# A change to a kernel

A Trainium2 kernel in Tile. Each change is traced through the code before it is run; then its result is given, and at the end why.

## The inputs

From the reference program:

~~~python
kernel_name = 'mk_pixart_seq_d2_seqx_r4_bf32a9'
~~~

The reference program's inputs, by name, type and shape:

~~~text
x: float32 [8, 512, 256]
cond_1024: float32 [8, 256]
ctx_768: float32 [8, 64, 192]
L0_xcond_adaln_w: float32 [2304, 256]
L0_xcond_adaln_b: float32 [2304]
L0_xcond_qn_w: float32 [16]
L0_xcond_qn_b: float32 [16]
L0_xcond_kn_w: float32 [16]
L0_xcond_kn_b: float32 [16]
L0_xcond_ca_in_w: float32 [768, 256]
L0_xcond_ca_in_b: float32 [768]
L0_xcond_ca_out_w: float32 [256, 256]
L0_xcond_ca_out_b: float32 [256]
L0_xcond_cond_w: float32 [256, 192]
L0_xcond_cond_b: float32 [256]
L0_xcond_w1: float32 [1024, 256]
L0_xcond_w3: float32 [1024, 256]
L0_xcond_w2: float32 [256, 1024]
L1_xcond_ln1_w: float32 [256]
L1_xcond_ln1_b: float32 [256]
L1_xcond_g1_w: float32 [256, 256]
L1_xcond_g1_b: float32 [256]
L1_xcond_b1_w: float32 [256, 256]
L1_xcond_b1_b: float32 [256]
L1_xcond_ln2_w: float32 [256]
L1_xcond_ln2_b: float32 [256]
L1_xcond_g2_w: float32 [256, 256]
L1_xcond_g2_b: float32 [256]
L1_xcond_b2_w: float32 [256, 256]
L1_xcond_b2_b: float32 [256]
L1_xcond_sa_wq: float32 [256, 1024]
L1_xcond_sa_wkv: float32 [256, 2048]
L1_xcond_sa_wo: float32 [1024, 256]
L1_xcond_sa_bo: float32 [256]
L1_xcond_ca_lnc_w: float32 [192]
L1_xcond_ca_lnc_b: float32 [192]
L1_xcond_ca_wq: float32 [256, 1024]
L1_xcond_ca_wkv: float32 [192, 2048]
L1_xcond_ca_wo: float32 [1024, 256]
L1_xcond_ca_bo: float32 [256]
L1_xcond_ff_w1: float32 [256, 1024]
L1_xcond_ff_b1: float32 [1024]
L1_xcond_ff_w2: float32 [1024, 256]
L1_xcond_ff_b2: float32 [256]
~~~

## The kernel

This version passes the check below. Parts that the changes do not touch are left out, as marked.

~~~python
from contextlib import ExitStack
import numpy as np
import concourse.bass as bass
import concourse.tile as tile
from concourse import mybir
from concourse.masks import make_identity
from concourse._compat import with_exitstack
F32 = mybir.dt.float32
I32 = mybir.dt.int32
AF = mybir.ActivationFunctionType
ALU = mybir.AluOpType
AX = mybir.AxisListType
ENG = mybir.EngineType
B, N, D, H, T, CD, FF = 8, 512, 256, 16, 64, 192, 1024
P = 128
NT = N // P
EPS0, EPS1 = 1e-6, 1e-5
HD0, HD1 = D // H, 64
DX = D + HD0
NPAIR = H // 2
_COLS = {}
_n = 0
for _name, _w in (("qw", 1), ("qb", 1), ("kw", 1), ("kb", 1), ("bq", 2), ("bk", 2), ("condb", 2),
                  ("ln1w", 2), ("ln1b", 2), ("ln2w", 2), ("ln2b", 2), ("lncw", 2), ("lncb", 2),
                  ("ffb1", 8), ("mask", 8), ("parity", 2)):
    _COLS[_name] = (_n, _n + _w)
    _n += _w
NCOL = _n
_ROWS = {n: (i * D, (i + 1) * D) for i, n in enumerate(("bv", "cab0", "sabo", "cabo", "ffb2"))}
SH_SA, SC_SA, G_SA, SH_CA, SC_CA, G_CA, SH_FF, SC_FF, G_FF = (i * D for i in range(9))
BOUND = 1e18
class Block:
    def __init__(self, scores, values):
        self.scores, self.values = scores, values
        self.before, self.after = [], []
def run_blocks(blocks, beside=None):
    beside = dict(beside or {})
    for fn in beside.pop(-1, []):
        fn()
    early, late = {}, {}
    for i, bl in enumerate(blocks):
        for lead, fn in bl.before:
            early.setdefault(max(i - lead, 0), []).append(fn)
        for lag, fn in bl.after:
            late.setdefault(i + 1 + lag, []).append(fn)
    i = 0
    while i <= len(blocks) or any(k >= i for k in (*late, *beside)):
        for fn in early.get(i, []):
            fn()
        if i < len(blocks):
            for fn in blocks[i].scores:
                fn()
        if 1 <= i <= len(blocks):
            for fn in blocks[i - 1].values:
                fn()
        for fn in (*late.get(i, []), *beside.get(i, [])):
            fn()
        i += 1
def fast_path(ctx: ExitStack, tc: tile.TileContext, a: dict, out: bass.AP):
    nc = tc.nc
    const = ctx.enter_context(tc.tile_pool(name="const", bufs=1))
    xpool = ctx.enter_context(tc.tile_pool(name="xpool", bufs=1))
    small = ctx.enter_context(tc.tile_pool(name="small", bufs=4))
    dram = ctx.enter_context(tc.tile_pool(name="dram", bufs=2, space=bass.MemoryType.DRAM))
    psum = ctx.enter_context(tc.tile_pool(name="psum", bufs=2, space=bass.MemoryType.PSUM))
# ... lines 66 to 71 left out
        return psum.tile([P, 512], F32, tag="D", name="ps_D", bufs=1)
    def bank_x():
        turns[0] += 1
        n = turns[0] % (2 + len(extra))
        if n < len(extra):
            return extra[n]()
        return psum.tile([P, 512], F32, tag="X", name="ps_X", bufs=2)
    extra.append(bank_d)
    def mm(o, lhsT, rhs, start=True, stop=True):
        nc.tensor.matmul(o, lhsT, rhs, start=start, stop=stop)
    ident = const.tile([P, P], F32, name="ident")
    make_identity(nc, ident)
    ones = const.tile([1, P], F32, name="ones")
    nc.gpsimd.memset(ones, 1.0)
    mhalf = const.tile([P, 64], F32, name="mhalf")
    nc.gpsimd.memset(mhalf, -0.5)
    cols = const.tile([P, NCOL], F32, name="cols")
# ... lines 89 to 91 left out
    chk = const.tile([P, 2, 128], F32, name="chk")
    nc.vector.memset(chk, 1.0)
# ... lines 94 to 97 left out
    def col(name):
        lo, hi = _COLS[name]
        return cols[:, lo:hi]
    def row(name):
        lo, hi = _ROWS[name]
        return rows[:, lo:hi]
    checks = [0]
    def check(src):
        c = checks[0]
        checks[0] += 1
        for i, op in enumerate((ALU.max, ALU.min)):
            nc.vector.tensor_reduce(chk[:, i, c : c + 1], src, AX.X, op)
    xs = [xpool.tile([P, NT, D], F32, name=f"x{b}") for b in range(B)]
    def load_x(b):
        nc.sync.dma_start(xs[b], a["x"][b].rearrange("(t p) d -> p t d", p=P))
    def load_w(name, place, p=P):
        w = wpool.tile([P, 2048], F32, tag=f"w{place}", name=f"w_{name}", bufs=1)
        k = a[name].shape[0] // p
# ... lines 116 to 127 left out
    def rstd_of(var, n, eps):
        r = small.tile([P, 64], F32, tag="rstd", name="rstd")
        nc.vector.tensor_scalar_add(r[:, :n], var, eps)
        nc.gpsimd.tensor_tensor(r[:, :n], r[:, :n], mhalf[:, :n], ALU.pow)
        return r
    def layernorm(dst, src, eps, parts=NT, width=D):
        st = small.tile([P, NT, 6], F32, tag="st", name="st")
        mv = small.tile([P, NT, 2], F32, tag="mv", name="mv")
        for t in range(parts):
            nc.vector.bn_stats(st[:, t, :], src[:, t, :])
            nc.vector.bn_aggr(mv[:, t, :], st[:, t, :])
        r = rstd_of(mv[:, :parts, 1], parts, eps)
        for t in range(parts):
            nc.vector.tensor_scalar(dst[:, t, :width], src[:, t, :], mv[:, t, 0:1], r[:, t : t + 1],
                                    ALU.subtract, ALU.mult)
    l0 = ctx.enter_context(ExitStack())
    keep0 = l0.enter_context(tc.tile_pool(name="keep0", bufs=1))
    modT = keep0.tile([P, 8, B], F32, name="modT")
    w_q0 = keep0.tile([P, 2, D], F32, name="w_q0")
    w_o0 = keep0.tile([P, 2, D], F32, name="w_o0")
    kb0 = keep0.tile([P, 2, B, 2, T], F32, name="kb0")
    vb0 = keep0.tile([P, B, NPAIR, 2, HD0], F32, name="vb0")
    qk_cols = keep0.tile([P, 2], F32, name="qk_cols")
    modd = dram.tile([B, 9 * D], F32, name="modd")
    sa0 = l0.enter_context(ExitStack())
    wk = sa0.enter_context(tc.tile_pool(name="sa0", bufs=2, side="right"))
    hs = [wk.tile([P, NT, H, 32], F32, name=f"h{i}", bufs=1) for i in range(2)]
# ... lines 155 to 245 stand in the diff
            mm(ps[:, :D], kvT[:, kc, t * P : (t + 1) * P], wv0[:, kc, :], kc == 0, kc == 1)
        pv = ps[:, :D].rearrange("p (h e d) -> p h e d", e=2, d=HD0)
        bv = row("bv").rearrange("p (h e d) -> p h e d", e=2, d=HD0)
        for i in range(2):
            r = slice(T * i, T * i + T)
# ... lines 251 to 261 stand in the diff
                                        ALU.add, ALU.mult)
                nc.vector.tensor_scalar(bm[:, k, :], gbT[:, lo + k, :], 1.0, col(wb)[:, k : k + 1],
                                        ALU.add, ALU.mult)
                nc.vector.tensor_tensor(bm[:, k, :], bm[:, k, :], gbT[:, lo + 2 + k, :], ALU.add)
    ctx_z = sp.tile([P, 4, CD], F32, name="ctx_z")
    def context1():
        for k in range(2):
            ps = bank_x()
            for t in range(4):
                nc.tensor.transpose(ps[:96, t * P : (t + 1) * P], ctx_z[:, t, k * 96 : (k + 1) * 96], ident)
            nc.vector.tensor_scalar(ctxzT[:, k, :], ps[:96, :], col("lncw")[:96, k : k + 1],
                                    col("lncb")[:96, k : k + 1], ALU.mult, ALU.add)
    def spread(dst, b, lo, n):
        nc.sync.dma_start(dst, modd[b : b + 1, lo : lo + n].to_broadcast([P, n]))
    def transposed(pool, z, b, am, bm, bufs=2):
        hT = pool.tile([P, 2, N], F32, tag="hT", name="hT", bufs=bufs)
        for k in range(2):
            ps = bank_x()
            for t in range(NT):
                nc.tensor.transpose(ps[:, t * P : (t + 1) * P], z[:, t, k * P : (k + 1) * P], ident)
            nc.scalar.activation(hT[:, k, :], ps, AF.Identity, bias=bm[:, k, b : b + 1], scale=am[:, k, b : b + 1])
        return hT
    def normed(pool, b, eps):
        z = pool.tile([P, NT, D], F32, tag="z", name="z", bufs=1)
        layernorm(z, xs[b], eps)
        return z
    def add_row(b, r):
        nc.gpsimd.tensor_tensor(xs[b], xs[b], r[:, None, :].to_broadcast([P, NT, D]), ALU.add)
# ... lines 290 to 293 left out
        ps = bank_x()
# ... lines 295 to 297 left out
    def add_to(b):
        def take(qp, ps):
            x = xs[b][:, 2 * qp : 2 * qp + 2, :]
            nc.vector.tensor_tensor(x, ps, x, ALU.add)
        return take
    def add_gated(pool, b, gate):
        def take(qp, ps):
            tmp = pool.tile([P, 2, D], F32, tag="tmp", name="tmp", bufs=1)
            nc.vector.tensor_tensor(tmp, ps, gate[:, None, :].to_broadcast([P, 2, D]), ALU.mult)
            x = xs[b][:, 2 * qp : 2 * qp + 2, :]
            nc.vector.tensor_tensor(x, x, tmp, ALU.add)
        return take
    def flat(d):
        v = d.rearrange({2: "h n -> (h n)", 3: "j e n -> (j e n)"}[len(d.shape)])
        return v.rearrange("(p i) -> p i", p=P)
    blocks = []
    beside = {}
    def at(i, fn):
        beside.setdefault(max(i, -1), []).append(fn)
    CYCLE = H + 2
    X0, X1 = 9, 13
# ... lines 319 to 367 stand in the diff
            lo = c * P + par * HD0
            for t in range(NT):
                nc.tensor.transpose(ps[:, t * P : (t + 1) * P], s["z"][:, t, lo : lo + P], ident)
            q = wk.tile([P, N], F32, tag="q", name="q", bufs=2)
            k = wk.tile([P, N], F32, tag="k", name="k", bufs=2)
            nc.scalar.activation(q, ps, AF.Identity, bias=qk_cols[:, 1:2], scale=qk_cols[:, 0:1])
            nc.vector.tensor_scalar(k, ps, col("kw"), col("kb"), ALU.mult, ALU.add)
            s[g] = (q, k)
        def block(g, kt):
            c, par = divmod(g, 2)
            pr = {}
            def score():
                q, k = s[g]
                pss = [bank_s() for _ in range(2)]
                for j in range(4):
                    r = slice(32 * j, 32 * j + HD0)
                    mm(pss[j // 2][:, j % 2, :], k[r, kt * P : (kt + 1) * P], q[r, :])
                for u in range(2):
                    pr[u] = wk.tile([P, 2, N], F32, tag="p", name="p", bufs=4)
                    nc.scalar.activation(pr[u], pss[u], AF.Exp, scale=HD0 ** -0.5)
            def value():
                if kt == 0:
                    s["o", g] = bank_o()
                for j in range(4):
                    mm(s["o", g][32 * j : 32 * j + 32, :], s["h"][:, kt, 8 * c + 2 * j + par, :], pr[j // 2][:, j % 2, :],
# ... lines 393 to 398 left out
        def group_back(g):
            c, par = divmod(g, 2)
# ... lines 401 to 403 left out
            for t in range(NT):
                nc.tensor.transpose(ps[:, t * P : (t + 1) * P], s["oT", g][:, t * P : (t + 1) * P], ident)
            o = s["attn"][:, :, c * P : (c + 1) * P].rearrange("p t (j e d) -> p t j e d", j=4, e=2)[:, :, :, par, :]
            i = ps.rearrange("p (t j e) -> p t j e", t=NT, j=4)
            inv = small.tile([P, NT, 4], F32, tag="inv", name="inv")
            den = small.tile([P, NT, 4], F32, tag="den", name="den")
            nc.vector.tensor_copy(den, i[:, :, :, HD0])
            nc.vector.reciprocal(inv, den)
            nc.vector.tensor_tensor(o, i[:, :, :, 0:HD0], inv[:, :, :, None].to_broadcast([P, NT, 4, HD0]), ALU.mult)
            check(inv.rearrange("p t j -> p (t j)"))
            if g == 3:
                at_, x = s["attn"], xs[b]
                gate = s["bc"][:, None, 2 * D : 3 * D].to_broadcast([P, NT, D])
                nc.gpsimd.tensor_tensor(at_, at_, gate, ALU.mult)
                nc.gpsimd.tensor_tensor(x, x, at_, ALU.add)
        n = 0
        for g in range(4):
            for kt in range(NT):
                while n in (X0, X1):
                    n += 1
                i = base + n
# ... lines 425 to 441 stand in the diff
                            at(i - 4, lambda c=c: head_scale(c))
                if kt == 0:
                    at(i - 2, lambda g=g: queries_keys(g))
                if kt == NT - 1:
                    at(i + 1, lambda g=g: group_end(g))
                    at(i + 2, lambda g=g: group_back(g))
                n += 1
    def batch2(b):
        s = {}
        base = CYCLE * (b + 1)
        def prepare():
            s["gate"] = gate = wk2.tile([P, D], F32, tag="gate", name="gate", bufs=3)
            spread(gate, b, G_CA, D)
            s["z"] = normed(wk2, b, EPS0)
            gb = wk2.tile([P, D], F32, tag="gb", name="gb", bufs=1)
            nc.gpsimd.tensor_tensor(gb, gate, row("cab0"), ALU.mult)
            add_row(b, gb)
        def turn():
            s["hT"] = transposed(wk2, s["z"], b, modT[:, 2:4, :], modT[:, 0:2, :])
        def queries(c):
# ... lines 462 to 465 left out
            nc.vector.tensor_scalar_add(q, ps, col("bq")[:, c : c + 1])
        def block(c):
            def score():
                pss = [bank_s() for _ in range(2)]
                for j in range(4):
                    r = slice(32 * j, 32 * j + 32)
                    mm(pss[j // 2][:, j % 2, :], kb0[r, c, b, :, :].rearrange("p e t -> p (e t)"), s[c][r, :])
                for u in range(2):
                    s["p", c, u] = p = wk.tile([P, 2, N], F32, tag="p", name="p", bufs=4)
                    nc.scalar.activation(p, pss[u], AF.Exp, scale=HD0 ** -0.5)
            def value():
                o = bank_x()
                for j in range(4):
                    mm(o[32 * j : 32 * j + 32, :], vb0[:, b, 4 * c + j, :, :].rearrange("p e d -> p (e d)"),
# ... lines 480 to 493 left out
        def inverse(c):
# ... lines 495 to 500 left out
            nc.sync.dma_start(rb, rd.rearrange("j e n -> (j e) n")[:, None, :].to_broadcast([8, HD0, N]))
# ... lines 502 to 507 left out
        for c, n in enumerate((X0, X1)):
            blocks[base + n] = block(c)
            at(base + n + 3, lambda c=c: inverse(c))
            at(base + n + 5, lambda c=c: scaled(c))
        for qp in range(2):
            at(base + CYCLE + 1 + qp, lambda qp=qp: project_out(qp, lambda k: s["oT", k], w_o0, 2,
                                                            add_gated(wk2, b, s["gate"])))
    def batch3(b):
        s = {}
        base = CYCLE * (b + 2) + (3 if b in (B - 3, B - 2) else 0)
        def prepare():
            s["gate"] = gate = wk3.tile([P, D], F32, tag="gate3", name="gate3")
            spread(gate, b, G_FF, D)
            s["z"] = normed(wk2, b, EPS0)
        def turn():
            s["hT"] = transposed(wk2, s["z"], b, modT[:, 6:8, :], modT[:, 4:6, :])
        def up(f):
            if f == 0:
                s["hid"] = wk3.tile([P, 8, N], F32, tag="hid", name="hid", bufs=1)
            fs = slice(f * P, (f + 1) * P)
# ... lines 528 to 534 left out
            nc.scalar.activation(t, pss[0], AF.Tanh, scale=0.5)
            nc.vector.scalar_tensor_tensor(t, t, 1.0, pss[0], ALU.add, ALU.mult)
            nc.vector.tensor_tensor(s["hid"][:, f, :], pss[1], t, ALU.mult)
        def down(t):
            qp, j = divmod(t, 2)
            if j == 0:
                s["ps"] = bank_x()
            project_tile(s["ps"], j, lambda k: s["hid"][:, k, :], w_2, 8, t)
            if j == 1:
                add_gated(wk2, b, s["gate"])(qp, s["ps"].rearrange("p (j d) -> p j d", j=2))
        at(base + 5, prepare)
        at(base + 7, turn)
        for f in range(8):
            at(base + 8 + f, lambda f=f: up(f))
        for t in range(4):
            at(base + 16 + t, lambda t=t: down(t))
    blocks = [Block([], []) for _ in range(CYCLE * (B + 2))]
# ... lines 552 to 565 stand in the diff
        t1 = wk.tile([P, N], F32, tag="t1", name="t1")
        t2 = wk.tile([P, N], F32, tag="t2", name="t2")
        t1, t2 = (t[:, :].rearrange("p (j n) -> p j n", n=shape[-1]) for t in (t1, t2))
        nc.vector.tensor_tensor(t1, ps, c.to_broadcast(shape), ALU.mult)
        for i in range(2):
            src, d = slice(64 * i, 64 * i + 64), slice(64 - 64 * i, 128 - 64 * i)
            nc.vector.tensor_tensor(t2[d], ps[src], sn[src].to_broadcast([64, *shape[1:]]), ALU.mult)
        nc.gpsimd.tensor_tensor(dst, t1, t2, ALU.add)
    kv1_stack = ExitStack()
    kv1 = {}
    def open_keys1():
        kv1["pool"] = pool = kv1_stack.enter_context(tc.tile_pool(name="kv1", bufs=2))
        kv1["w"] = w = pool.tile([96, 2, H * HD1], F32, name="w_ck", bufs=1)
        load_k(w, a["ca_wk2"], 96)
        for n in ("rope_c", "rope_s2"):
            kv1[n] = t = pool.tile([P, T], F32, name=f"t_{n}", bufs=1)
            nc.sync.dma_start(t, a[n][:, 0:T])
    def keys1(p):
# ... lines 584 to 593 stand in the diff
        nonlocal wk2
        sp_stack.close()
        wk2 = l0.enter_context(tc.tile_pool(name="ca0", bufs=2))
        open_keys1()
    def open_ff():
        nonlocal wk3, w_1, w_3, w_2
        kv1_stack.close()
        wk3 = l0.enter_context(tc.tile_pool(name="ff0", bufs=2))
        w_1, w_3, w_2 = (wk3.tile([P, k, n // k], F32, tag=name, name=name, bufs=1)
                         for name, k, n in (("w_1", 2, 2048), ("w_3", 2, 2048), ("w_2", 8, 2048)))
        for w, name in ((w_1, "w1T"), (w_3, "w3T"), (w_2, "w2T")):
            load_k(w, a[name])
    def open_block1():
        nonlocal wpool, nk, rope_c, rope_s, w_sq, w_sk, w_sv, w_so
        sa0.close()
        wpool = ctx.enter_context(tc.tile_pool(name="wpool", bufs=5, side="right"))
        nk = ctx.enter_context(tc.tile_pool(name="nk", bufs=1, side="right"))
        rope_c, rope_s = load_table("rope_c", "c"), load_table("rope_s4", "s")
        w_sq = load_w("sa_wq4", 0)
        w_sk = load_w("sa_wk4", 1)
        w_sv = load_w("sa_wv", 2)
        w_so = load_w("sa_wo", 3)
    def first_norm():
        nonlocal ready
        ready = normed(nk, 0, EPS1)
        add_row(0, row("sabo"))
    def first_turn():
        nonlocal ready
        ready = transposed(nk, ready, 0, a1, b1, 1)
# ... lines 623 to 637 stand in the diff
    kvs = []
    def kv_first():
        w = wpool.tile([P, 2, NPAIR, 2, T], F32, tag="w4", name="kv", bufs=1)
        kvs.append((w[:, 0], w[:, 1]))
        return kvs[0]
    def load_kb(b):
        for i in range(4):
            r = slice(32 * i, 32 * i + 32)
            nc.sync.dma_start(kvs[b % 2][0][r, :, i % 2, :], k_d[r, :, b, :])
    def load_vb(b):
        for e in range(2):
            r = slice(64 * e, 64 * e + 64)
# ... lines 650 to 654 left out
        ps = bank_x()
# ... lines 656 to 660 left out
    with tc.tile_pool(name="ph4", bufs=2) as wk:
        NG = H // 4
# ... lines 663 to 665 left out
        def last(slot, fn):
            steps.setdefault(slot, []).append(fn)
        def batch4(b):
            s = {}
            base = 2 * NG * b
            def rows_():
                s["z"] = normed(nk, b, EPS1)
# ... lines 673 to 675 left out
            def values(half, ts):
                if ts[0] == 0:
                    s["v", half] = wk.tile([P, NT, 512], F32, tag="v", name="v")
                for t in ts:
                    ps = bank_x()
                    for k in range(2):
                        mm(ps, s["hT"][:, k, t * P : (t + 1) * P], w_sv[:, k, half * 512 : (half + 1) * 512],
                           k == 0, k == 1)
                    nc.scalar.copy(s["v", half][:, t, :], ps)
            def turned(g, w, tag, pss=None):
                even, odd = pss or (bank_x(), bank_x())
                for e, ps in enumerate((even, odd)):
# ... lines 688 to 694 left out
                nc.gpsimd.tensor_tensor(r[0], ec, os, ALU.subtract)
# ... lines 696 to 700 left out
            def score(g, kt):
                pss = [bank_s() for _ in range(2)]
                for e in range(2):
                    for j in range(4):
                        r = slice(32 * j, 32 * j + 32)
                        mm(pss[j // 2][:, j % 2, :], s["k", g][e][r, kt * P : (kt + 1) * P], s["q", g][e][r, :],
                           e == 0, e == 1)
                for u in range(2):
                    s["p", g, kt, u] = pr = wk.tile([P, 2, N], F32, tag="p", name="p", bufs=6)
                    nc.scalar.activation(pr, pss[u], AF.Exp, scale=HD1 ** -0.5)
# ... lines 711 to 754 left out
            def inverse_back(g):
                d = s["inv", g]
                for u in range(2):
                    s["rb", g, u] = rb = wk.tile([P, N], F32, tag="rb", name="rb", bufs=3)
                    for e in range(2):
                        queue(g).dma_start(rb[64 * e : 64 * e + 64, :],
                                           d[2 * u + e : 2 * u + e + 1, :].to_broadcast([64, N]))
            def scaled(g, engines=None):
                for u, eng in enumerate(engines or [nc.gpsimd] * 2):
                    o = s["oT", 2 * g + u]
                    eng.tensor_tensor(o, o, s["rb", g, u], ALU.mult)
            def out_tiles(qp):
                project_out(qp, lambda k: s["oT", k], w_so, 8, add_to(b))
            if b:
                last(base - 5, rows_)
                last(base - 3, turn)
                last(base - 3, lambda: queries(0))
                last(base - 2, lambda: values(0, (0, 1)))
                last(base - 2, lambda: keys(0))
# ... lines 774 to 832 left out
        with tc.manual_schedule(engines={ENG.PE, ENG.DVE, ENG.Activation, ENG.Pool}):
# ... lines 834 to 836 left out
    with tc.tile_pool(name="ph5", bufs=2) as wk:
        w_f1 = load_w("ff_w1", 1)
        w_f2 = load_w("ff_w2", 3)
        kvs.append(tuple(wk.tile([P, NPAIR, 2, T], F32, name=n, bufs=1) for n in ("kb", "vb")))
        turned_rows = {0: ready}
        def rows_(i):
# ... lines 843 to 877 left out
        def sums(b, half):
# ... lines 879 to 888 left out
            s["rec", half] = rec = wk.tile([P, 8 * N // P], F32, tag="rec", name="rec")
# ... lines 890 to 911 left out
            project_tile(s["ps"], t % 2, lhsT, w, 8, t)
# ... lines 913 to 1005 left out
        with tc.manual_schedule(engines={ENG.PE, ENG.DVE, ENG.Activation, ENG.Pool}):
# ... lines 1007 to 1011 left out
        self.before, self.after = [], []
# ... lines 1013 to 1034 left out
def general_path(ctx: ExitStack, tc: tile.TileContext, a: dict, out: bass.AP):
    nc = tc.nc
    const = ctx.enter_context(tc.tile_pool(name="const", bufs=1))
    xpool = ctx.enter_context(tc.tile_pool(name="xpool", bufs=1))
    wpool = ctx.enter_context(tc.tile_pool(name="wpool", bufs=7))
    small = ctx.enter_context(tc.tile_pool(name="small", bufs=4))
# ... lines 1041 to 1049 left out
    def bank_x():
        return bank("X", 2)
    def mm(o, lhsT, rhs, start=True, stop=True):
        nc.tensor.matmul(o, lhsT, rhs, start=start, stop=stop)
    ident = const.tile([P, P], F32, name="ident")
# ... lines 1055 to 1057 left out
    ones = const.tile([1, P], F32, name="ones")
    nc.gpsimd.memset(ones, 1.0)
    cols = const.tile([P, NCOL], F32, name="cols")
# ... lines 1061 to 1065 left out
    def col(name):
        lo, hi = _COLS[name]
        return cols[:, lo:hi]
    def row(name):
        lo, hi = _ROWS[name]
        return rows[:, lo:hi]
    xs = [xpool.tile([P, NT, D], F32, name=f"x{b}") for b in range(B)]
    def load_x(b):
        nc.sync.dma_start(xs[b], a["x"][b].rearrange("(t p) d -> p t d", p=P))
# ... lines 1075 to 1090 left out
    def layernorm(dst, src, eps, parts=NT, width=D):
        st = small.tile([P, NT, 6], F32, tag="st", name="st")
        mv = small.tile([P, NT, 2], F32, tag="mv", name="mv")
        for t in range(parts):
            nc.vector.bn_stats(st[:, t, :], src[:, t, :])
            nc.vector.bn_aggr(mv[:, t, :], st[:, t, :])
        r = rstd_of(mv[:, :parts, 1], parts, eps)
        for t in range(parts):
            nc.vector.tensor_scalar(dst[:, t, :width], src[:, t, :], mv[:, t, 0:1], r[:, t : t + 1],
                                    ALU.subtract, ALU.mult)
    l0 = ctx.enter_context(ExitStack())
    keep0 = l0.enter_context(tc.tile_pool(name="keep0", bufs=1))
    selb = keep0.tile([B, B, P], F32, name="selb")
    mod = keep0.tile([B, 9 * D], F32, name="mod")
    modT = keep0.tile([P, 8, B], F32, name="modT")
    kvT = keep0.tile([P, 2, B * T], F32, name="kvT")
    kT0 = keep0.tile([P, 2, B * T], F32, name="kT0")
    wv0 = keep0.tile([P, 2, D], F32, name="wv0")
    with tc.tile_pool(name="setup", bufs=1) as sp:
        cT = sp.tile([P, 2, B], F32, name="cT")
# ... lines 1111 to 1113 left out
        adaw = sp.tile([P, 2, 9 * D], F32, name="adaw")
        for lo, hi in ((0, 3 * D), (3 * D, 9 * D)):
            nc.sync.dma_start(adaw[:, :, lo:hi], a["adaln_wT"][:, lo:hi].rearrange("(k p) f -> p k f", p=P))
        load_x(0)
        ctx_in = sp.tile([P, 4, CD], F32, name="ctx_in")
        nc.sync.dma_start(ctx_in, a["ctx"].rearrange("(t p) d -> p t d", p=P))
        ctxT = sp.tile([96, 2, B * T], F32, name="ctxT")
        nc.sync.dma_start(ctxT, a["ctxT"].rearrange("(k p) t -> p k t", p=96))
        condw = sp.tile([96, 2, D], F32, name="condw")
        nc.sync.dma_start(condw, a["cond_wT"].rearrange("(k p) f -> p k f", p=96))
        wk0 = sp.tile([P, 2, D], F32, name="wk0")
# ... lines 1125 to 1128 left out
        gbw = sp.tile([P, 2, 4 * D], F32, name="gbw")
# ... lines 1130 to 1135 left out
        scT = sp.tile([P, 2, B], F32, name="scT")
        nc.scalar.activation(scT, cT, AF.Silu)
        def linear_rows(dst, xT, w, bias, width):
            for lo in range(0, width, 512):
                n = min(512, width - lo)
                ps = bank_x()
                for kc in range(2):
                    mm(ps[:B, :n], xT[:, kc, :], w[:, kc, lo : lo + n], kc == 0, False)
                mm(ps[:B, :n], ones[:, :B], bias[:, lo : lo + n], False, True)
                nc.scalar.copy(dst[:, lo : lo + n], ps[:B, :n])
        def to_columns(dst, src, chunks):
            ps = bank_t()
            for i, lo in enumerate(chunks):
                nc.tensor.transpose(ps[:, i * B : (i + 1) * B], src[:, lo : lo + P], ident[:B, :B])
            nc.vector.tensor_copy(dst.rearrange("p c b -> p (c b)"), ps[:, : len(chunks) * B])
# ... lines 1151 to 1153 left out
        for lo in (2, 6):
# ... lines 1155 to 1159 left out
            nc.vector.tensor_scalar_add(kvT[:, m, :], ps, col("condb")[:, m : m + 1])
# ... lines 1161 to 1164 left out
            nc.vector.tensor_scalar_add(kT0[:, m, :], ps, col("bk")[:, m : m + 1])
        gb = sp.tile([B, 4 * D], F32, name="gb")
        linear_rows(gb, cT, gbw, gbb, 4 * D)
        gbT = sp.tile([P, 8, B], F32, name="gbT")
        to_columns(gbT, gb, [k * P for k in range(8)])
        for (am, bm, lo, w, wb) in ((a1, b1, 0, "ln1w", "ln1b"), (a2, b2, 4, "ln2w", "ln2b")):
# ... lines 1171 to 1176 left out
        ctx_z = sp.tile([P, 4, CD], F32, name="ctx_z")
# ... lines 1178 to 1190 left out
    def spread(dst, b, lo, n):
        ps = bank_x()
        mm(ps[:, :n], selb[:, b, :], mod[:, lo : lo + n])
        nc.scalar.copy(dst, ps[:, :n])
    def softmax_rows(ps, p, den):
        nm = small.tile([P, 1], F32, tag="nm", name="nm")
        nc.vector.tensor_reduce(nm, ps, AX.X, ALU.max, negate=True)
        nc.scalar.activation(p, ps, AF.Exp, bias=nm, accum_out=den)
# ... lines 1199 to 1201 left out
        nc.vector.tensor_reduce(nm, sv, AX.X, ALU.max, negate=True)
# ... lines 1203 to 1209 left out
        ps = bank_t()
# ... lines 1211 to 1234 left out
    with tc.tile_pool(name="ph1", bufs=2) as wk:
        items = []
        def batch1(b):
            s = {}
            def norm():
                bc = wk.tile([P, 3 * D], F32, tag="bc", name="bc")
                spread(bc[:, 0 : 2 * D], b, SH_SA, 2 * D)
                spread(bc[:, 2 * D : 3 * D], b, G_SA, D)
                h = wk.tile([P, NT, DX], F32, tag="h", name="h")
                nc.gpsimd.memset(h[:, :, D:DX], 0.0)
                layernorm(h, xs[b], EPS0)
                hx = h[:, :, 0:D]
                nc.gpsimd.tensor_tensor(hx, hx, bc[:, None, D : 2 * D].to_broadcast([P, NT, D]), ALU.mult)
                nc.gpsimd.tensor_tensor(hx, hx, bc[:, None, 0:D].to_broadcast([P, NT, D]), ALU.add)
                z = wk.tile([P, NT, DX], F32, tag="zx", name="zx")
                nc.gpsimd.memset(z[:, :, D:DX], 0.0)
                hv = hx.rearrange("p t (h d) -> p t h d", d=HD0)
                zv = z[:, :, 0:D].rearrange("p t (h d) -> p t h d", d=HD0)
                mean = small.tile([P, NT, H], F32, tag="mean", name="mean", bufs=2)
                nc.vector.tensor_reduce(mean, hv, AX.X, ALU.add)
                nc.vector.tensor_scalar_mul(mean, mean, 1.0 / HD0)
                nc.vector.tensor_tensor(zv, hv, mean[:, :, :, None].to_broadcast([P, NT, H, HD0]), ALU.subtract)
                sq = wk.tile([P, NT, D], F32, tag="tok", name="sq")
                nc.scalar.activation(sq, z[:, :, 0:D], AF.Square)
                var = small.tile([P, NT, H], F32, tag="var", name="var", bufs=2)
                nc.vector.tensor_reduce(var, sq.rearrange("p t (h d) -> p t h d", d=HD0), AX.X, ALU.add)
                nc.vector.tensor_scalar_mul(var, var, 1.0 / HD0)
                r = rstd_of(var.rearrange("p t h -> p (t h)"), NT * H, EPS0)
                rv = r.rearrange("p (t h) -> p t h", t=NT)
                nc.vector.tensor_tensor(zv, zv, rv[:, :, :, None].to_broadcast([P, NT, H, HD0]), ALU.mult)
                s.update(bc=bc, h=h, z=z)
            def queries_keys(g):
                c, par = divmod(g, 2)
# ... lines 1268 to 1276 left out
            def head(g, j):
                c, par = divmod(g, 2)
                hd = 8 * c + 2 * j + par
# ... lines 1280 to 1313 left out
            def group_back(g):
                c, par = divmod(g, 2)
# ... lines 1316 to 1321 left out
                if g == 3:
                    at, x = s["attn"], xs[b]
                    gate = s["bc"][:, None, 2 * D : 3 * D].to_broadcast([P, NT, D])
# ... lines 1325 to 1336 left out
        qk_cols = keep0.tile([P, 2], F32, name="qk_cols")
# ... lines 1338 to 1344 left out
    with tc.tile_pool(name="ph2", bufs=2) as wk:
        items = []
        def batch2(b):
            s = {}
            def prepare():
                gate = wk.tile([P, D], F32, tag="gate", name="gate", bufs=3)
# ... lines 1351 to 1406 left out
                nc.vector.tensor_tensor(tmp, ps, s["gate"][:, None, :].to_broadcast([P, 2, D]), ALU.mult)
# ... lines 1408 to 1420 left out
    with tc.tile_pool(name="ph3", bufs=2) as wk:
        def prepare3(b):
            gate = wk.tile([P, D], F32, tag="gate", name="gate")
# ... lines 1424 to 1426 left out
        for b in range(B):
            gate, hT = ready
# ... lines 1429 to 1452 left out
    def rope(wk, ps, c, sn, shape, sums):
# ... lines 1454 to 1457 left out
        for i in range(4):
            src = slice(32 * i, 32 * i + 32)
# ... lines 1460 to 1463 left out
        ps = bank_x()
# ... lines 1465 to 1475 left out
    with tc.tile_pool(name="ph4", bufs=2) as wk:
        items = []
        def batch4(b):
            s = {}
            def norm():
                s["hT"] = normed_T(wk, xs[b], b, EPS1, a1, b1)
            def values(half, ts):
                if ts[0] == 0:
                    s["v", half] = wk.tile([P, NT, 512], F32, tag="v", name="v", bufs=3)
# ... lines 1485 to 1544 left out
    with tc.tile_pool(name="ph5", bufs=2) as wk:
        items = []
        def batch5(b):
            s = {}
            def norm():
                s["hT"] = normed_T(wk, xs[b], b, EPS1, a1, b1)
# ... lines 1551 to 1611 left out
    with tc.tile_pool(name="ph6", bufs=2) as wk:
# ... lines 1613 to 1635 left out
def _layout(inputs):
# ... lines 1637 to 1665 left out
    cols = np.zeros((P, NCOL), f)
    def put(name, v):
        lo, hi = _COLS[name]
# ... lines 1669 to 1704 left out
~~~

## The check

Each version is built for the chip and then run in the instruction-level simulator with its race detector on. The run must end, and the outputs must be finite and agree with the reference within bounds. A version can fail by a data race, a semaphore race, a deadlock, NaN or inf, wrong values, a read of memory that it has not written, or a refusal by the build. The simulator fills memory that was never written with NaN and refuses most reads of bytes that still belong to an earlier tile. Tile gives a tile its slot at its first write; tiles of one tag take their slots in the order in which the code first writes them, while other ready work may be reordered; a deadlock over slots is found when the kernel is built.

## Change 1, to the kernel above

~~~diff
--- before.py
+++ after.py
@@ -155,91 +155,109 @@
     sp_stack = ExitStack()
     sp = sp_stack.enter_context(tc.tile_pool(name="setup", bufs=1))
     cT = sp.tile([P, 2, B], F32, name="cT")
-    nc.sync.dma_start(cT, a["cT"].rearrange("(k p) b -> p k b", p=P))
-    mod = sp.tile([B, 9 * D], F32, name="mod")
-    nc.sync.dma_start(mod, a["adaln_b"].to_broadcast([B, 9 * D]))
     adaw = sp.tile([P, 2, 9 * D], F32, name="adaw")
-    def load_k(dst, src, p=P):
-        nc.sync.dma_start(dst, src.rearrange("(k p) f -> p k f", p=p))
-    load_k(adaw[:, :, 0 : 2 * D], a["adaln_wT"][:, 0 : 2 * D])
-    load_x(0)
-    nc.sync.dma_start(cols, a["cols"])
-    load_k(adaw[:, :, 2 * D : 3 * D], a["adaln_wT"][:, 2 * D : 3 * D])
-    load_k(adaw[:, :, 3 * D :], a["adaln_wT"][:, 3 * D :])
+    scT = sp.tile([P, 2, B], F32, name="scT")
+    sc32 = sp.tile([P, 2, 32], F32, name="sc32")
+    c32 = sp.tile([P, 2, 32], F32, name="c32")
+    sc0 = sp.tile([P, 2, P], F32, name="sc0")
+    mod = sp.tile([P, 768], F32, name="mod")
+    gb = sp.tile([P, D], F32, name="gb")
     ctxT = sp.tile([96, 2, B * T], F32, name="ctxT")
     condw = sp.tile([96, 2, D], F32, name="condw")
     wk0 = sp.tile([P, 2, D], F32, name="wk0")
     wv0 = sp.tile([P, 2, D], F32, name="wv0")
-    gb = sp.tile([B, 4 * D], F32, name="gb")
     gbw = sp.tile([P, 2, 4 * D], F32, name="gbw")
     ctx_in = sp.tile([P, 4, CD], F32, name="ctx_in")
+    def load_k(dst, src, p=P):
+        nc.sync.dma_start(dst, src.rearrange("(k p) f -> p k f", p=p))
     def load_rest():
         load_k(ctxT, a["ctxT"], 96)
         load_k(condw, a["cond_wT"], 96)
+        for j in range(4):
+            nc.sync.dma_start(gb[32 * j : 32 * j + B, :], a["gb_b"][:, D * j : D * j + D].to_broadcast([B, D]))
         nc.sync.dma_start(ctx_in, a["ctx"].rearrange("(t p) d -> p t d", p=P))
         load_k(wk0, a["wkT"])
+        load_x(1)
         load_k(wv0, a["wvT"])
         nc.sync.dma_start(rows, a["rows"].to_broadcast([P, 5 * D]))
-        nc.sync.dma_start(gb, a["gb_b"].to_broadcast([B, 4 * D]))
         load_k(gbw, a["gb_w"])
         load_k(w_q0, a["wqT"])
         load_k(w_o0, a["woT"])
-        for b in range(1, B):
+        for b in range(2, B):
             load_x(b)
-    scT = sp.tile([P, 2, B], F32, name="scT")
-    nc.scalar.activation(scT, cT, AF.Tanh, scale=0.5)
-    nc.vector.scalar_tensor_tensor(scT, scT, 1.0, cT, ALU.add, ALU.mult)
-    nc.vector.tensor_scalar_mul(scT, scT, 0.5)
-    def linear_rows(dst, xT, w, lo, n):
-        ps = bank_x()
-        for kc in range(2):
-            mm(ps[:B, :n], xT[:, kc, :], w[:, kc, lo : lo + n], kc == 0, kc == 1)
-        nc.vector.tensor_tensor(dst[:, lo : lo + n], ps[:B, :n], dst[:, lo : lo + n], ALU.add)
-    def to_columns(dst, src, chunks):
-        ps = bank_x()
-        for i, lo in enumerate(chunks):
-            nc.tensor.transpose(ps[:, i * B : (i + 1) * B], src[:, lo : lo + P], ident[:B, :B])
-        nc.vector.tensor_copy(dst.rearrange("p c b -> p (c b)"), ps[:, : len(chunks) * B])
     def awake(n):
         ps = bank_s()
         for _ in range(n):
             mm(ps[:, 0, 0:256], ident, chk.rearrange("p i c -> p (i c)"))
-    awake(4)
-    linear_rows(mod, scT, adaw, 0, 512)
-    nc.vector.tensor_scalar_add(mod[:, SC_SA : SC_SA + D], mod[:, SC_SA : SC_SA + D], 1.0)
     first_mod = bank_x()
-    mm(first_mod, ones, mod[0:1, 0 : 2 * D])
-    linear_rows(mod, scT, adaw, 512, 256)
-    nc.sync.dma_start(modd[:, 0 : 3 * D], mod[:, 0 : 3 * D])
-    awake(13)
-    for h in hs:
-        nc.gpsimd.memset(h, 0.0)
-        nc.gpsimd.memset(h[:, :, :, HD0 : HD0 + 1], 1.0)
-    nc.vector.tensor_copy(qk_cols, cols[:, 0:2])
+    ms = ExitStack()
+    ms.enter_context(tc.manual_schedule(engines={ENG.PE, ENG.DVE, ENG.Activation, ENG.Pool}))
+    nc.sync.dma_start(cT, a["cT"].rearrange("(k p) b -> p k b", p=P))
+    for k in range(2):
+        nc.scalar.dma_start(adaw[:, k, 0 : 2 * D], a["adaln_wT"][k * P : (k + 1) * P, 0 : 2 * D])
+    for t in range(NT):
+        nc.sync.dma_start(xs[0][:, t, :], a["x"][0][t * P : (t + 1) * P, :])
+    nc.vector.memset(mod, 0.0)
+    nc.vector.memset(gb, 0.0)
+    nc.gpsimd.memset(hs[0][:, :, :, HD0 + 1 : 32], 0.0)
+    nc.gpsimd.memset(hs[0][:, :, :, HD0 : HD0 + 1], 1.0)
+    nc.gpsimd.memset(sc32, 0.0)
+    nc.gpsimd.memset(c32, 0.0)
+    for j in range(4):
+        nc.sync.dma_start(mod[32 * j : 32 * j + B, 0 : 2 * D],
+                          a["adaln_b"][:, 2 * D * j : 2 * D * j + 2 * D].to_broadcast([B, 2 * D]))
+    nc.sync.dma_start(mod[0:B, 2 * D :], a["adaln_b"][:, 8 * D :].to_broadcast([B, D]))
+    nc.sync.dma_start(cols, a["cols"])
+    load_k(adaw[:, :, 2 * D :], a["adaln_wT"][:, 2 * D :])
+    nc.scalar.activation(scT, cT, AF.Tanh, scale=0.5)
+    nc.vector.scalar_tensor_tensor(scT, scT, 1.0, cT, ALU.add, ALU.mult)
+    nc.vector.tensor_scalar_mul(scT, scT, 0.5)
+    nc.vector.tensor_copy(sc0, scT[:, :, 0:1].to_broadcast([P, 2, P]))
+    awake(6)
+    for k in range(2):
+        mm(first_mod, sc0[:, k, :], adaw[:, k, 0 : 2 * D], k == 0, False)
+    mm(first_mod, ones, mod[0:1, 0 : 2 * D], False, False)
+    mm(first_mod[:, D : 2 * D], ones, chk[0:1].rearrange("p i c -> p (i c)"), False, True)
+    awake(16)
     def modulation():
-        for lo in range(3 * D, 9 * D, 512):
-            linear_rows(mod, scT, adaw, lo, 512)
-        nc.vector.tensor_scalar_mul(mod[:, G_FF : G_FF + D], mod[:, G_FF : G_FF + D], 0.5)
-        nc.sync.dma_start(modd[:, 3 * D :], mod[:, 3 * D :])
-        to_columns(modT, mod, [lo + k * P for lo in (SH_CA, SC_CA, SH_FF, SC_FF) for k in range(2)])
-        for lo in (2, 6):
-            nc.vector.tensor_scalar_add(modT[:, lo : lo + 2, :], modT[:, lo : lo + 2, :], 1.0)
+        ps = bank_x()
+        for k in range(2):
+            for j in range(4):
+                mm(ps[32 * j : 32 * j + 32, :], sc32[:, k, :], adaw[:, k, 2 * D * j : 2 * D * j + 2 * D], k == 0, k == 1)
+        nc.vector.tensor_tensor(mod[:, 0 : 2 * D], ps, mod[:, 0 : 2 * D], ALU.add)
+        nc.vector.tensor_scalar_add(mod[0:B, D : 2 * D], mod[0:B, D : 2 * D], 1.0)
+        for j in range(4):
+            nc.sync.dma_start(modd[:, 2 * D * j : 2 * D * j + 2 * D], mod[32 * j : 32 * j + B, 0 : 2 * D])
+    def modulation_end():
+        ps = bank_x()
+        for k in range(2):
+            mm(ps[:32, :D], sc32[:, k, :], adaw[:, k, 8 * D :], k == 0, k == 1)
+        last = mod[0:32, 2 * D :]
+        nc.vector.tensor_tensor(last, ps[:32, :D], last, ALU.add)
+        nc.vector.tensor_scalar_mul(last, last, 0.5)
+        nc.sync.dma_start(modd[:, 8 * D :], mod[0:B, 2 * D :])
+    def modulation_columns():
+        ps = bank_x()
+        for c in range(4):
+            nc.tensor.transpose(ps[:, c * P : (c + 1) * P], mod[:, c * P : (c + 1) * P], ident)
+        v = ps.rearrange("p (c j r) -> p c j r", c=4, j=4)
+        nc.vector.tensor_copy(modT[:, 0:2, :], v[:, 2:4, 1, 0:B])
+        nc.vector.tensor_scalar_add(modT[:, 2:4, :], v[:, 0:2, 2, 0:B], 1.0)
+        nc.vector.tensor_copy(modT[:, 4:6, :], v[:, 0:2, 3, 0:B])
+        nc.vector.tensor_scalar_add(modT[:, 6:8, :], v[:, 2:4, 3, 0:B], 1.0)
     kvT = sp.tile([P, 2, B * T], F32, name="kvT")
-    def context0():
-        nc.gpsimd.memset(vb0, 0.0)
-        for m in range(2):
-            ps = bank_x()
-            for kc in range(2):
-                mm(ps, condw[:, kc, m * P : (m + 1) * P], ctxT[:, kc, :], kc == 0, kc == 1)
-            nc.vector.tensor_scalar_add(kvT[:, m, :], ps, col("condb")[:, m : m + 1])
-    def keys0():
-        for m in range(2):
-            ps = bank_x()
-            for kc in range(2):
-                mm(ps, wk0[:, kc, m * P : (m + 1) * P], kvT[:, kc, :], kc == 0, kc == 1)
-            for e in range(2):
-                nc.vector.tensor_scalar(kb0[:, m, :, e, :], ps.rearrange("p (b t) -> p b t", b=B),
-                                        col("bk")[:, m : m + 1], col("parity")[:, e : e + 1], ALU.add, ALU.mult)
+    def context0(m):
+        ps = bank_x()
+        for kc in range(2):
+            mm(ps, condw[:, kc, m * P : (m + 1) * P], ctxT[:, kc, :], kc == 0, kc == 1)
+        nc.vector.tensor_scalar_add(kvT[:, m, :], ps, col("condb")[:, m : m + 1])
+    def keys0(m):
+        ps = bank_x()
+        for kc in range(2):
+            mm(ps, wk0[:, kc, m * P : (m + 1) * P], kvT[:, kc, :], kc == 0, kc == 1)
+        for e in range(2):
+            nc.vector.tensor_scalar(kb0[:, m, :, e, :], ps.rearrange("p (b t) -> p b t", b=B),
+                                    col("bk")[:, m : m + 1], col("parity")[:, e : e + 1], ALU.add, ALU.mult)
     def values0(t):
         ps = bank_x()
         for kc in range(2):
@@ -251,11 +269,20 @@
             for e in range(2):
                 nc.vector.tensor_tensor(vb0[T * e : T * e + T, 2 * t + i, :, e, :], pv[r, :, e, :], bv[r, :, e, :],
                                         ALU.add)
+    gbT = sp.tile([P, 8, B], F32, name="gbT")
     def modulation1():
-        for lo in range(0, 4 * D, 512):
-            linear_rows(gb, cT, gbw, lo, 512)
-        gbT = sp.tile([P, 8, B], F32, name="gbT")
-        to_columns(gbT, gb, [k * P for k in range(8)])
+        ps = bank_x()
+        for k in range(2):
+            for j in range(4):
+                mm(ps[32 * j : 32 * j + 32, :D], c32[:, k, :], gbw[:, k, D * j : D * j + D], k == 0, k == 1)
+        nc.vector.tensor_tensor(gb, ps[:, :D], gb, ALU.add)
+    def modulation1_columns():
+        ps = bank_x()
+        for k in range(2):
+            nc.tensor.transpose(ps[:, k * P : (k + 1) * P], gb[:, k * P : (k + 1) * P], ident)
+        nc.vector.tensor_copy(gbT.rearrange("p (j k) b -> p k j b", j=4),
+                              ps[:, :D].rearrange("p (k j r) -> p k j r", k=2, j=4)[:, :, :, 0:B])
+    def modulation1_end():
         for (am, bm, lo, w, wb) in ((a1, b1, 0, "ln1w", "ln1b"), (a2, b2, 4, "ln2w", "ln2b")):
             for k in range(2):
                 nc.vector.tensor_scalar(am[:, k, :], gbT[:, lo + k, :], 1.0, col(w)[:, k : k + 1],
@@ -319,49 +346,53 @@
     def batch1(b):
         s = {}
         base = CYCLE * b
-        def norm(half=None):
-            if not half:
-                s["bc"] = bc = wk.tile([P, 3 * D], F32, tag="bc", name="bc")
+        def parts(v, c, par):
+            hd = slice(8 * c, 8 * c + 8) if par is None else slice(8 * c + par, 8 * c + 8, 2)
+            return v.rearrange("p t (h d) -> p t h d", d=HD0)[:, :, hd]
+        def norm():
+            s["bc"] = bc = wk.tile([P, 3 * D], F32, tag="bc", name="bc")
+            s["h"] = hs[b % 2]
+            s["hv"] = s["h"][:, :, :, 0:HD0]
+            s["ln"] = ln = wk.tile([P, NT, D], F32, tag="ln", name="ln", bufs=1)
+            layernorm(ln, xs[b], EPS0)
+            if b:
                 spread(bc, b, SH_SA, 3 * D)
-                s["h"] = hs[b % 2]
-                s["hv"] = s["h"][:, :, :, 0:HD0]
-                s["ln"] = ln = wk.tile([P, NT, D], F32, tag="ln", name="ln", bufs=1)
-                layernorm(ln, xs[b], EPS0)
-            lo, n = (0, D) if half is None else (half * P, P)
-            eng, rows_ = (nc.gpsimd, s["bc"]) if b else (nc.vector, first_mod)
-            ln = s["ln"][:, :, lo : lo + n]
-            eng.tensor_tensor(ln, ln, rows_[:, None, D + lo : D + lo + n].to_broadcast([P, NT, n]), ALU.mult)
-            lv = ln.rearrange("p t (h d) -> p t h d", d=HD0)
-            shift = rows_[:, lo : lo + n].rearrange("p (h d) -> p h d", d=HD0)
-            eng.tensor_tensor(s["hv"][:, :, lo // HD0 : (lo + n) // HD0], lv,
-                              shift[:, None].to_broadcast([P, NT, n // HD0, HD0]), ALU.add)
-        def head_centre(c):
-            if c == 0:
-                s["z"] = wk.tile([P, NT, DX], F32, tag="zx", name="zx", bufs=1)
-                nc.gpsimd.memset(s["z"][:, :, D:DX], 0.0)
-            hv = s["hv"][:, :, 8 * c : 8 * c + 8]
-            z = s["z"][:, :, c * P : (c + 1) * P]
-            zv = z.rearrange("p t (h d) -> p t h d", d=HD0)
-            sh = [P, NT, 8]
-            mean = small.tile(sh, F32, tag="mean", name="mean", bufs=2)
+                nc.gpsimd.tensor_tensor(ln, ln, bc[:, None, D : 2 * D].to_broadcast([P, NT, D]), ALU.mult)
+                shift = bc[:, 0:D].rearrange("p (h d) -> p h d", d=HD0)
+                nc.gpsimd.tensor_tensor(s["hv"], ln.rearrange("p t (h d) -> p t h d", d=HD0),
+                                        shift[:, None].to_broadcast([P, NT, H, HD0]), ALU.add)
+        def first_modulated(c, par=None):
+            lv = parts(s["ln"], c, par)
+            n = lv.shape[2]
+            hv = s["hv"][:, :, 8 * c : 8 * c + 8] if par is None else s["hv"][:, :, 8 * c + par : 8 * c + 8 : 2]
+            sh, sc = (parts(first_mod[:, None, i * D : (i + 1) * D], c, par).to_broadcast([P, NT, n, HD0])
+                      for i in range(2))
+            nc.vector.tensor_tensor(lv, lv, sc, ALU.mult)
+            nc.vector.tensor_tensor(hv, lv, sh, ALU.add)
+        def head_rows():
+            s["z"] = wk.tile([P, NT, DX], F32, tag="zx", name="zx", bufs=1)
+            nc.gpsimd.memset(s["z"][:, :, D if b else 0 : DX], 0.0)
+        def head_centre(c, par=None):
+            hv = s["hv"][:, :, 8 * c : 8 * c + 8] if par is None else s["hv"][:, :, 8 * c + par : 8 * c + 8 : 2]
+            sh = [P, NT, hv.shape[2]]
+            mean = small.tile(sh, F32, tag=f"mean{sh[2]}", name="mean", bufs=2)
             nc.vector.tensor_reduce(mean, hv, AX.X, ALU.add)
             nc.vector.tensor_scalar_mul(mean, mean, 1.0 / HD0)
-            nc.vector.tensor_tensor(zv, hv, mean[:, :, :, None].to_broadcast([*sh, HD0]), ALU.subtract)
-        def head_var(c):
-            sh = [P, NT, 8]
-            sq = s["ln"][:, :, c * P : (c + 1) * P]
-            nc.scalar.activation(sq, s["z"][:, :, c * P : (c + 1) * P], AF.Square)
-            s["var", c] = var = small.tile(sh, F32, tag="var", name="var", bufs=2)
-            nc.vector.tensor_reduce(var, sq.rearrange("p t (h d) -> p t h d", d=HD0), AX.X, ALU.add)
+            nc.vector.tensor_tensor(parts(s["z"][:, :, 0:D], c, par), hv,
+                                    mean[:, :, :, None].to_broadcast([*sh, HD0]), ALU.subtract)
+        def head_var(c, par=None):
+            sq, z = parts(s["ln"], c, par), parts(s["z"][:, :, 0:D], c, par)
+            sh = [P, NT, z.shape[2]]
+            nc.scalar.activation(sq, z, AF.Square)
+            s["var", c, par] = var = small.tile(sh, F32, tag=f"var{sh[2]}", name="var", bufs=2)
+            nc.vector.tensor_reduce(var, sq, AX.X, ALU.add)
             nc.vector.tensor_scalar(var, var, 1.0 / HD0, EPS0, ALU.mult, ALU.add)
-        def head_scale(c, par=None):
-            hd = slice(0, 8) if par is None else slice(par, 8, 2)
-            n = 8 if par is None else 4
-            zv = s["z"][:, :, c * P : (c + 1) * P].rearrange("p t (h d) -> p t h d", d=HD0)[:, :, hd]
-            r = small.tile([P, NT, n], F32, tag=f"rstd0{n}", name="rstd0", bufs=2)
+        def head_scale(c, par=None, eng=None):
+            var, z = s["var", c, par], parts(s["z"][:, :, 0:D], c, par)
+            n = z.shape[2]
             half = mhalf[:, 0 : NT * n].rearrange("p (t h) -> p t h", t=NT)
-            nc.gpsimd.tensor_tensor(r, s["var", c][:, :, hd], half, ALU.pow)
-            nc.gpsimd.tensor_tensor(zv, zv, r[:, :, :, None].to_broadcast([P, NT, n, HD0]), ALU.mult)
+            nc.gpsimd.tensor_tensor(var, var, half, ALU.pow)
+            (eng or nc.gpsimd).tensor_tensor(z, z, var[:, :, :, None].to_broadcast([P, NT, n, HD0]), ALU.mult)
         def queries_keys(g):
             c, par = divmod(g, 2)
             ps = bank_x()
@@ -425,17 +456,29 @@
                 blocks[i] = block(g, kt)
                 if g == 0 and kt == 0:
                     if b == 0:
-                        at(-1, lambda: norm(0))
-                        at(-1, lambda: head_centre(0))
-                        at(-1, lambda: head_var(0))
-                        at(-1, lambda: head_scale(0, 0))
-                        at(0, lambda: head_scale(0, 1))
-                        at(0, lambda: norm(1))
-                        at(0, lambda: head_centre(1))
-                        at(1, lambda: head_var(1))
-                        at(1, lambda: head_scale(1))
+                        def before():
+                            head_rows()
+                            norm()
+                            nc.vector.tensor_copy(qk_cols, cols[:, 0:2])
+                            first_modulated(0, 0)
+                            head_centre(0, 0)
+                            head_var(0, 0)
+                            head_scale(0, 0, nc.vector)
+                        def gate():
+                            spread(s["bc"][:, 2 * D : 3 * D], b, G_SA, D)
+                        at(-1, before)
+                        at(0, lambda: first_modulated(0, 1))
+                        at(0, lambda: head_centre(0, 1))
+                        at(1, lambda: head_var(0, 1))
+                        at(1, lambda: head_scale(0, 1))
+                        at(2, lambda: first_modulated(1))
+                        at(3, lambda: head_centre(1))
+                        at(4, lambda: head_var(1))
+                        at(4, lambda: head_scale(1))
+                        at(6, gate)
                     else:
                         at(i - 10, norm)
+                        at(i - 6, head_rows)
                         for c in range(2):
                             at(i - 6, lambda c=c: head_centre(c))
                             at(i - 5, lambda c=c: head_var(c))
@@ -552,14 +595,26 @@
     for b in range(B):
         batch1(b)
     at(-1, load_rest)
+    at(0, lambda: nc.vector.tensor_copy(sc32[:, :, 0:B], scT))
     at(1, modulation)
-    at(3, context0)
-    at(5, keys0)
-    for t in range(4):
-        at(7 + t, lambda t=t: values0(t))
-    at(12, modulation1)
-    at(5, lambda: layernorm(ctx_z, ctx_in, EPS1, 4, CD))
-    at(14, context1)
+    at(3, modulation_columns)
+    at(3, modulation_end)
+    at(4, lambda: context0(0))
+    at(5, lambda: context0(1))
+    at(6, lambda: nc.gpsimd.memset(vb0, 0.0))
+    at(7, lambda: keys0(0))
+    at(8, lambda: keys0(1))
+    for h in hs[1:]:
+        at(5, lambda h=h: nc.gpsimd.memset(h[:, :, :, HD0 + 1 : 32], 0.0))
+        at(5, lambda h=h: nc.gpsimd.memset(h[:, :, :, HD0 : HD0 + 1], 1.0))
+    for t, i in enumerate((9, 9, 11, 12)):
+        at(i, lambda t=t: values0(t))
+    at(9, lambda: layernorm(ctx_z, ctx_in, EPS1, 4, CD))
+    at(12, lambda: nc.vector.tensor_copy(c32[:, :, 0:B], cT))
+    at(13, modulation1)
+    at(13, context1)
+    at(14, modulation1_columns)
+    at(15, modulation1_end)
     k_d = dram.tile([P, NPAIR, B, T], F32, name="k_d", bufs=1)
     v_d = dram.tile([P, NPAIR, B, T], F32, name="v_d", bufs=1)
     def rope_pair(wk, ps, c, sn, shape, dst):
@@ -584,10 +639,11 @@
         ps = bank_x()
         for k in range(2):
             mm(ps, kv1["w"][:, k, p * P : (p + 1) * P], ctxzT[:, k, :], k == 0, k == 1)
-        q = kv1["pool"].tile([P, N], F32, tag="q", name="q")
+        kv1[p] = q = kv1["pool"].tile([P, N], F32, tag="q", name="q", bufs=3)
         rope_pair(kv1["pool"], ps.rearrange("p (j n) -> p j n", j=B), kv1["rope_c"][:, None, :], kv1["rope_s2"][:, None, :],
                   [P, B, T], q.rearrange("p (j n) -> p j n", j=B))
-        nc.sync.dma_start(k_d[:, p], q.rearrange("p (b t) -> p b t", b=B))
+    def store_keys1(p):
+        nc.sync.dma_start(k_d[:, p], kv1[p].rearrange("p (b t) -> p b t", b=B))
     wk2 = wk3 = w_1 = w_3 = w_2 = None
     wpool = nk = rope_c = rope_s = w_sq = w_sk = w_sv = w_so = ready = None
     def open_cross():
@@ -623,15 +679,16 @@
     at(CYCLE, open_cross)
     for p in range(NPAIR):
         at(CYCLE + 2 + 2 * p, lambda p=p: keys1(p))
-    at(2 * CYCLE, open_ff)
+        at(CYCLE + 5 + 2 * p, lambda p=p: store_keys1(p))
+    at(2 * CYCLE + 2, open_ff)
     at(CYCLE * B + X1 + 3, open_block1)
     at(CYCLE * (B + 1) + 10, first_norm)
     at(CYCLE * (B + 1) + 12, first_turn)
     for b in range(B):
         batch2(b)
         batch3(b)
-    with tc.manual_schedule(engines={ENG.PE, ENG.DVE, ENG.Activation, ENG.Pool}):
-        run_blocks(blocks, beside)
+    run_blocks(blocks, beside)
+    ms.close()
     l0.close()
     extra.clear()
     cross = {}
~~~

### Trace

1. The diff, in order.
   - Setup tiles: `mod` becomes [P, 768] and `gb` [P, D]. `sc32`, `c32` and `sc0` are new.
   - `load_rest` loads `gb` in four quadrants and takes x1 early. x0 is loaded per t.
   - `manual_schedule` opens through `ms` before the prelude and closes after `run_blocks`.
   - `first_mod` is now accumulated from four matmuls.
   - `modulation` is split in three, and `modulation1` likewise.
   - `context0` and `keys0` run per m, and the `vb0` memset moves to slot 6.
   - batch1: `parts`, `first_modulated`, `head_rows` and per-parity head functions. Tags become mean4/8 and var4/8.
   - `beside` slots are renumbered, and hs[1] is filled at 5.
   - `keys1` stores later with `q` bufs=3, and `open_ff` moves to 2*CYCLE+2.

2. Space. Removed from sp: 9216 (`mod`) + 4096 (`gb`) = 13312 bytes. Added: 3072 + 1024 + 256 + 256 + 1024 = 5632. It shrinks. The kv1 pool gains one 2048-byte `q`. The ff0 pool that replaces it holds 24 KiB of weights plus a 16 KiB `hid`, more than kv1's 8192 + 512 + 6144 + 8192. Closed.

3. `first_mod` values. `sc0` is scT's batch 0 repeated over 128 columns, so `mm(first_mod, sc0[:, k, :], adaw[:, k, 0 : 2 * D], k == 0, False)` gives batch 0's row on every partition. `mod[0:1, 0:2*D]` is the raw bias, since j=0 put `adaln_b[0:512]` in rows 0..7 and `modulation` adds to it only in slot 1. The last matmul adds 1·1 to columns 256..511 from `chk`, which `nc.vector.memset(chk, 1.0)` filled; the first `check` comes after group 0. The Trainium skill (PSUM) says a matmul without `first_mm` adds where the bit is set and that on hardware `last_mm` changes nothing, so on the chip a final matmul over half the columns is sound.

4. Can `first_mod`'s bank be overwritten, or the rotation deadlock? `bank_x` rotates over three tiles: two X and one D. The initial turn count is left out, so every phase is tried. Call 1 is `first_mod`; call 2 is `queries_keys(0)` at -1; call 3 is `modulation` at 1; call 4 is `queries_keys(1)` (g=1, n=4) at 2. At worst the fourth call needs call 1's slot. Its last reader, `at(2, lambda: first_modulated(1))`, is appended in the g==0 branch, before g=1's entry in slot 2. DVE can finish that read without the fourth bank. Closed without a cycle.

5. Prelude order under the manual schedule.
   - ACT: two DMA issues, then Tanh on cT.
   - DVE: memsets of `mod` and `gb`, scT, sc0, then norm.
   - Pool: memsets only.
   - PE: awake(6), four matmuls, awake(16).
   - The matmuls need sc0 (DVE, after ACT), adaw, and mod's DMA (after the DVE memset). None of these waits on a later PE instruction. `sc32` is copied at 0 and read at 1; `c32` at 12 and 13.

6. `modulation`. For k=0,1 and j=0..3, outputs `ps[32*j:32*j+32,:]` have M=32, one quadrant each. Does j=1's start erase j=0's partial? The PSUM page confines the cleared bits to the quadrants written, so the four interleaved groups are independent. All 128 rows of `ps` are written, with zeros in rows 8..31 of each quadrant because `sc32` is zero there. `mod` rows were memset, so nothing is NaN.
   - modd chunk j covers 512j..512j+511. G_SA=512 is j=1, columns 0..255; G_CA=1280 is j=2, columns 256..511. G_FF=2048 comes from `modulation_end`, whose rows 0..31 of columns 512..767 are written and then halved. SC_SA receives its +1 at `mod[0:B, D:2D]`.

7. `modulation_columns`: v[q,c,j,b] is value 512j + 128c + q.
   - SH_CA=768: j=1, c=2,3. SC_CA=1024: j=2, c=0,1.
   - SH_FF=1536: j=3, c=0,1. SC_FF=1792: j=3, c=2,3.
   - The four lines use exactly these indices, and batch2 and batch3 take modT 0:2/2:4 and 4:6/6:8 as shift/scale. It runs at 3, after `modulation` at 1.

8. `modulation1`: gb[32j+b, c] is bias 256j+c plus the product with raw cT, as before. After the transposes, ps column 128k+32j+b holds value 256j+128k+q. The output view `(j k)` gives chunk 2j+k, matching `gbT[:, lo + k, :]`. The end runs at 15, and sp closes at 18. Closed.

9. Partial z: does `queries_keys(0)` at -1 transpose odd heads that are not there? `head_rows` for b=0 memsets 0:DX, so they are zero. Scores use rows 32j..32j+15, the even heads.
   - Odd heads: modulated and centred at 0, scaled at 1, transposed at 2. Its columns 128..143 are still zeros and land in partitions 112..127, which no score reads.
   - c=1: 2, 3, 4, then `queries_keys(2)` (n=8) at 6, and g=3 (n=14) at 12.
   - For b=1, `head_rows` is at 12 too, but batch1(0)'s entry was appended earlier, so the single zx slot passes in order. Within that slot `head_rows` precedes both `head_centre` calls.

10. hs[0]: columns 0..15 come from `first_modulated`, 16 is ones, 17..31 zeros. Value blocks read one head at a time: group 0 from i=1 reads even heads, group 1 from i=5 odd heads written at 0, group 2 from i=9 heads written at 2. hs[1] is filled at 5; norm of b=1 is at 8. `ln` (bufs=1) is last used by b=0 at 4.

11. var tags: var4 holds (0,0) and (0,1). For b>=1 two var8 tiles are live between i-5 and i-4, with bufs=2. The in-place pow takes [P,4,n] against mhalf's 4n<=32 columns. Views such as [4, 4, 16] with steps 256, 32, 1 have three free dims, and each DVE multiply has at most one PSUM input; GpSimd gets SBUF only.

12. `bc` for b=0: only columns 512..767 are written, by `gate` at 6, after modd's write at 1. Only the gate columns are read, at group_back(3). Its first write at 6 precedes b=1's at 8, so tag order holds.

13. Context: kvT at 4 and 5; keys0 at 7 and 8; vb0 memset at 6 before values0 at 9..12. `ctx_z` at 9, `context1` at 13. Closed.

14. kv1: keys1(p) at 20+2p, store at 23+2p; the tile of p+3 comes at 26+2p, so three slots suffice. The last store is at 37 and `open_ff` at 38. batch3(0) first needs wk3 at 36+5=41. Closed.

15. No fault was found. The riskiest new access is the long-lived `first_mod` bank, closed by `at(2, lambda: first_modulated(1))` preceding the fourth `bank_x` call. What remains is the schedule's behaviour over the wider manual region, where step 5 shows no cycle. Forecast: it passes.

Verdict before the run: it passes the check (chance of passing: 88 in 100).

### Result

The version passed the check. It also gave the right result on a Trainium2 chip.

## Why change 1 passed

A near version read memory that it had not written, or went out of bounds:

~~~text
RuntimeError: Attempt to read data for sbuf tensor qk_cols_109 (id: 32) accessed memory that's uninitialized
~~~

From that version to this one:

~~~diff
--- before.py
+++ after.py
@@ -221,5 +221,4 @@
     awake(16)
     def modulation():
-        nc.vector.tensor_copy(qk_cols, cols[:, 0:2])
         ps = bank_x()
         for k in range(2):
@@ -373,5 +372,5 @@
         def head_rows():
             s["z"] = wk.tile([P, NT, DX], F32, tag="zx", name="zx", bufs=1)
-            nc.gpsimd.memset(s["z"][:, :, D:DX], 0.0)
+            nc.gpsimd.memset(s["z"][:, :, D if b else 0 : DX], 0.0)
         def head_centre(c, par=None):
             hv = s["hv"][:, :, 8 * c : 8 * c + 8] if par is None else s["hv"][:, :, 8 * c + par : 8 * c + 8 : 2]
@@ -459,6 +458,7 @@
                     if b == 0:
                         def before():
+                            head_rows()
                             norm()
-                            head_rows()
+                            nc.vector.tensor_copy(qk_cols, cols[:, 0:2])
                             first_modulated(0, 0)
                             head_centre(0, 0)
~~~

The easiest place to break was `qk_cols`. The change removes the prelude copy `nc.vector.tensor_copy(qk_cols, cols[:, 0:2])`. Its first reader is `nc.scalar.activation(q, ps, AF.Identity, bias=qk_cols[:, 1:2], scale=qk_cols[:, 0:1])` in `queries_keys(0)`. For batch 0, `at(i - 2, ...)` with i = 0 is clamped by `max(i, -1)` to slot -1.

The near version made the copy inside `modulation`, which is registered at slot 1, two slots after that read. Its message, uninitialized `qk_cols_109`, fits exactly: the tile had no writer yet in code order. The message does not name the reading instruction; that activation is the likely one.

This version puts the copy in `before`, after `norm()`. `at(-1, before)` is appended ahead of `queries_keys(0)`, so the write is traced first, and Tile then has a write-then-read dependency between DVE and Activation to order. The source is supplied by `nc.sync.dma_start(cols, a["cols"])` in the prelude.

The deciding rule comes from the check and the message: memory must be written before it is read. The slot numbers come from the code. The same line of `before` does not depend on when `modulation` runs, so `modulation` may stay at slot 1.

The trace in hindsight. The recounted space sum (5632 bytes against 13312), the `modd` and `modT` indices, the `bank_x` sequence and the slots for `keys1` and `open_ff` agree with the code.

The trace is incomplete, however: it never follows `qk_cols`, although its copy moved from the prelude into `before`. Step 9 covers the other input of the same early `queries_keys(0)`, z, and step 15 calls `first_mod` the riskiest access. The pass was therefore forecast without closing the risk that the near run exposed.

The result settles the doubt that step 15 leaves about the wider `manual_schedule`, where step 5 found no cycle. Step 4 rests partly on left-out lines, since the initial turn count and the first contents of `extra` are not printed; it tries every phase.

To carry over. When a setup copy is moved out of a prelude into slotted work, compute the slot of its first reader, including any clamp such as `max(i, -1)`, and check that the copy is registered before it.
